# A change to a kernel

A Trainium2 kernel in raw Bass. Each change is traced through the code before it is run; then its result is given, and at the end why.

## The inputs

From the reference program:

~~~python
kernel_name = 'mk_conv_seq_d2_conv_nchw512_0d2925'
_drawn_inputs = setup_inputs
def setup_inputs(seed: int = 0):
    np.random.seed(seed)
    _w = jnp.asarray
    def _rec_inputs():
        import jax
        import jax.numpy as jnp
        _gk = jax.random.key(seed)
        x = 7.22e-05 + 1 * jax.random.normal(jax.random.fold_in(_gk, 1), (4, 512, 64, 64), jnp.float32)
        return x
    x = _rec_inputs()
    def _L0_conv_setup():
        import jax, jax.numpy as jnp
        import numpy as np
        B, C, H, W = (4, 512, 64, 64)
        CI = C // 4
        key = jax.random.key(seed)
        ks = jax.random.split(key, 9)
        s = 1.0 / np.sqrt(C)
        si = 1.0 / np.sqrt(CI)
        return {'x': jax.random.normal(ks[0], (B, C, H, W), dtype=jnp.float32), 'wq': jax.random.uniform(ks[1], (CI, C), jnp.float32, -s, s), 'bq': jax.random.uniform(ks[2], (CI,), jnp.float32, -s, s), 'wk': jax.random.uniform(ks[3], (CI, C), jnp.float32, -s, s), 'bk': jax.random.uniform(ks[4], (CI,), jnp.float32, -s, s), 'wv': jax.random.uniform(ks[5], (CI, C), jnp.float32, -s, s), 'bv': jax.random.uniform(ks[6], (CI,), jnp.float32, -s, s), 'wo': jax.random.uniform(ks[7], (C, CI), jnp.float32, -si, si), 'bo': jax.random.uniform(ks[8], (C,), jnp.float32, -si, si)}
    _L0_conv_all = _L0_conv_setup()
    _L0_conv_in = {k: v for k, v in _L0_conv_all.items() if k in ('wq', 'bq', 'wk', 'bk', 'wv', 'bv', 'wo', 'bo', )}
    del _L0_conv_all
    def _L1_conv_setup():
        import jax, jax.numpy as jnp
        import numpy as np
        CB = 4
        CD = 128
        key = jax.random.key(seed)
        kx, kw = jax.random.split(key)
        x = jax.random.normal(kx, (8, 512, 128, 128), dtype=jnp.float32)
        wc = jax.random.normal(kw, (CB, CD, CD), dtype=jnp.float32) * 0.02
        return {'x': x, 'wc': wc}
    _L1_conv_all = _L1_conv_setup()
    _L1_conv_in = {k: v for k, v in _L1_conv_all.items() if k in ('wc', )}
    del _L1_conv_all
    return {
        "x": x,
        "L0_conv_wq": _L0_conv_in["wq"],
        "L0_conv_bq": _L0_conv_in["bq"],
        "L0_conv_wk": _L0_conv_in["wk"],
        "L0_conv_bk": _L0_conv_in["bk"],
        "L0_conv_wv": _L0_conv_in["wv"],
        "L0_conv_bv": _L0_conv_in["bv"],
        "L0_conv_wo": _L0_conv_in["wo"],
        "L0_conv_bo": _L0_conv_in["bo"],
        "L1_conv_wc": _L1_conv_in["wc"],
    }
def setup_inputs(seed=0):
    import zlib
    import numpy as np
    out = dict(_drawn_inputs(seed))
    spreads = {}
    factors = {'L0_conv_bq': 4.046, 'L0_conv_bk': 8.0, 'L0_conv_bv': 3.607}
    for name, (base, spread) in spreads.items():
        noise = np.random.default_rng([zlib.crc32(name.encode()), seed]).standard_normal(out[name].shape)
        drawn = base * np.exp(spread * noise) if base else spread * noise
        out[name] = jnp.asarray(drawn.astype(out[name].dtype))
    for name, factor in factors.items():
        out[name] = (out[name] * factor).astype(out[name].dtype)
    return out
~~~

## The kernel

This version passes the check below. Lines that stand in the diff are not repeated here, as marked.

~~~python
import concourse.bass as bass
from concourse import mybir
from contextlib import ExitStack
def attention_conv_kernel(nc: bass.Bass, x: bass.AP, wq: bass.AP, bq: bass.AP, wk: bass.AP,
                          bk: bass.AP, wv: bass.AP, bv: bass.AP, wo: bass.AP, bo: bass.AP,
                          wc: bass.AP, out: bass.AP):
    fp32 = mybir.dt.float32
    fp32r = mybir.dt.float32r
    ALU = mybir.AluOpType
    ACT = mybir.ActivationFunctionType
    AX = mybir.AxisListType
    B, C, H, W = x.shape
    N = H * W
    P = 128
    CT = C // P
    QC = 512
    CHUNKS = N // QC
# ... lines 18 to 24 stand in the diff
    with ctx:
        def sb(name, shape, dt=fp32):
# ... lines 27 to 88 stand in the diff
        s_ready = sem("s_ready")
        s_saved = sem("s_saved")
# ... lines 91 to 110 stand in the diff
        block = ctx.enter_context(nc.Block())
        @block.sync
        def _(sp):
# ... lines 114 to 170 stand in the diff
                if n:
                    pe.wait_ge(setup_saved, n)
                for c in range(CT):
# ... lines 174 to 241 stand in the diff
                    if ahead:
# ... lines 243 to 283 stand in the diff
                queries(g0 + 1)
# ... lines 285 to 346 stand in the diff
            pool.memset(ident[:, :], 0.0).then_inc(ident_zero, 1)
# ... lines 348 to 363 stand in the diff
                add = dve.tensor_tensor(M_sb[:, g, :], M_sb[:, g, :], ident[:, :], ALU.add)
# ... lines 365 to 391 stand in the diff
                                         in1=q_hi[:, :].bitcast(fp32), op0=ALU.add,
                                         op1=ALU.subtract).then_inc(q_lo_done, 1)
            def running_max(p, h, g):
                if h == 0:
                    dve.wait_ge(s_saved, PAIRS * g + p + 1)
                tile = s_sb[:, p, h, :]
                if p == 0 and h == 0:
                    dve.tensor_copy(max_ps[:, :], tile).then_inc(max_done, 1)
                    return
# ... lines 401 to 447 stand in the diff
                        running_max(p, h, g0)
# ... lines 449 to 457 stand in the diff
    import numpy as _np
    import concourse.bacc as _bacc
    from concourse import mybir as _mybir
    from concourse.bass_utils import run_bass_kernel_spmd as _run
    nc = _bacc.Bacc("TRN2", target_bir_lowering=False, num_devices=1)
    arrays, args = {}, []
    for name in _INS:
        a = _np.ascontiguousarray(inputs[name])
        arrays[f"in_{name}_dram"] = a
        args.append(nc.dram_tensor(f"in_{name}_dram", a.shape, _mybir.dt.from_np(a.dtype),
                                   kind="ExternalInput").ap())
    shape = tuple(inputs["x"].shape)
    out = nc.dram_tensor("out_dram", shape, _mybir.dt.float32, kind="ExternalOutput").ap()
    attention_conv_kernel(nc, *args, out)
    r = _run(nc, [arrays], core_ids=[0])
    return r.results[0]["out_dram"]
~~~

## The check

Each version is built for the chip and then run in the instruction-level simulator with its race detector on. The run must end, and the outputs must be finite and agree with the reference within bounds. A version can fail by a data race, a semaphore race, a deadlock, NaN or inf, wrong values, a read of memory that it has not written, or a refusal by the build. The simulator fills memory that was never written with NaN and refuses most reads of bytes that still belong to an earlier tile.

## Change 1, to the kernel above

~~~diff
--- before.py
+++ after.py
@@ -18,7 +18,8 @@
     PAIRS = N // P // 2
     PT = QC // P
     RING = 4
-    assert wq.shape[0] == P and wc.shape[1] == P and CHUNKS % 2 == 0
+    SPLIT_AT = PAIRS - 6
+    assert wq.shape[0] == P and wc.shape[1] == P and PAIRS == 2 * CHUNKS and PAIRS >= 8
     x_v = x.rearrange("b (c p) h w -> p b c (h w)", p=P)
     out_v = out.rearrange("b (c p) h w -> p b c (h w)", p=P)
     ctx = ExitStack()
@@ -27,62 +28,75 @@
             return ctx.enter_context(nc.sbuf_tensor(name, shape, dt))
         def sem(name):
             return ctx.enter_context(nc.semaphore(name))
-        w_nat = sb("w_nat", [P, 3, C])
-        wT = sb("wT", [P, 3, CT, P])
-        wo_sb = sb("wo_sb", [P, CT, P])
+        wT_hi = sb("wT_hi", [P, 3, CT, P], fp32r)
+        wT_lo = sb("wT_lo", [P, 3, CT, P], fp32r)
         M_sb = sb("M_sb", [P, CT, P])
         woM = sb("woM", [P, CT, P])
         bq_c = sb("bq_c", [P, 1])
         bk_c = sb("bk_c", [P, 1])
-        bv_row = sb("bv_row", [1, P])
-        bv_all = sb("bv_all", [P, P])
+        bv_c = sb("bv_c", [P, 1])
         bo_c = sb("bo_c", [P, CT])
-        boM = sb("boM", [P, CT])
+        y_bias = sb("y_bias", [P, CT])
         ident = sb("ident", [P, P])
         ones = sb("ones", [P, P])
-        x_a = sb("x_a", [P, CT, QC])
-        x_b = sb("x_b", [P, CT, QC])
+        s_sb = sb("s_sb", [P, PAIRS, 2, QC])
+        w_nat = s_sb[:, 0:2, :, :].rearrange("p a b n -> p (a b) n")
+        wo_nat = s_sb[:, 2, 0, :].rearrange("p (g c) -> p g c", g=CT)
+        x_raw = sb("x_raw", [P, CT, QC])
+        xs_hi = sb("xs_hi", [P, CT, QC], fp32r)
+        xs_lo = sb("xs_lo", [P, CT, QC], fp32r)
         k_hi = sb("k_hi", [P, N], fp32r)
         k_lo = sb("k_lo", [P, N], fp32r)
-        v_sb = sb("v_sb", [P, N // P, P])
+        v_nat = sb("v_nat", [P, PAIRS, P])
+        v_hi = sb("v_hi", [P, PAIRS, P], fp32r)
+        v_lo = sb("v_lo", [P, PAIRS, P], fp32r)
         q_hi = sb("q_hi", [P, QC], fp32r)
         q_lo = sb("q_lo", [P, QC], fp32r)
-        s_sb = sb("s_sb", [P, PAIRS, 2, QC])
-        p_sb = sb("p_sb", [P, RING, 2, QC])
+        p_nat = sb("p_nat", [P, RING, QC])
+        p_hi = sb("p_hi", [P, RING, QC], fp32r)
+        p_lo = sb("p_lo", [P, RING, QC], fp32r)
         max_sb = sb("max_sb", [P, QC])
         max_col = sb("max_col", [P, PT])
-        max_diag = sb("max_diag", [P, PT, P])
         max_all = sb("max_all", [P, QC])
         sum_sb = sb("sum_sb", [P, QC])
+        sum2_sb = sb("sum2_sb", [P, QC])
+        rsum_col = sb("rsum_col", [P, PT])
         rsum_all = sb("rsum_all", [P, QC])
+        diag = sb("diag", [P, PT, P])
         a_sb = sb("a_sb", [P, QC])
-        y_sb = sb("y_sb", [P, CT, QC])
         def bank(name, shape):
             return ctx.enter_context(nc.psum_tensor(name, shape, fp32))
         s_ps = bank("s_ps", [P, 2, 2, QC])
         pv_ps = bank("pv_ps", [P, QC])
-        maxb_ps = bank("maxb_ps", [P, QC])
+        p_ps = bank("p_ps", [P, QC])
         sum_ps = bank("sum_ps", [P, QC])
         max_ps = bank("max_ps", [P, QC])
         q_ps = s_ps[:, 0, 0, :]
         y_ps = [s_ps[:, 0, 1, :], s_ps[:, 1, 0, :], s_ps[:, 1, 1, :], s_ps[:, 0, 0, :]]
         max_t = max_ps[:, :].rearrange("p (k j) -> p k j", k=PT)
+        diag_row = diag[:, :, :].rearrange("p k j -> p (k j)")
         w_loaded = sem("w_loaded")
         consts_ready = sem("consts_ready")
         ident_zero = sem("ident_zero")
         m_ready = sem("m_ready")
         setup_ps = sem("setup_ps")
+        setup_hi = sem("setup_hi")
         setup_saved = sem("setup_saved")
-        xkv_a = sem("xkv_a")
-        xkv_b = sem("xkv_b")
+        xkv_loaded = sem("xkv_loaded")
         xq_loaded = sem("xq_loaded")
         xy_loaded = sem("xy_loaded")
         y_stored = sem("y_stored")
+        xkv_hi = sem("xkv_hi")
+        xkv_lo = sem("xkv_lo")
+        xkv_used = sem("xkv_used")
         k_ready = sem("k_ready")
         k_hi_done = sem("k_hi_done")
         k_lo_done = sem("k_lo_done")
-        v_ready = sem("v_ready")
-        v_saved = sem("v_saved")
+        v_hi_done = sem("v_hi_done")
+        v_lo_done = sem("v_lo_done")
+        v_nat_done = sem("v_nat_done")
+        xq_hi = sem("xq_hi")
+        xq_lo = sem("xq_lo")
         q_ready = sem("q_ready")
         q_hi_done = sem("q_hi_done")
         q_lo_done = sem("q_lo_done")
@@ -91,20 +105,25 @@
         max_done = sem("max_done")
         maxt_ready = sem("maxt_ready")
         maxcol_done = sem("maxcol_done")
-        diag_done = sem("diag_done")
+        maxdiag_done = sem("maxdiag_done")
         maxb_ready = sem("maxb_ready")
         maxb_saved = sem("maxb_saved")
         sub_done = sem("sub_done")
-        exp_done = sem("exp_done")
+        expn_done = sem("expn_done")
+        exps_done = sem("exps_done")
+        p_lo_done = sem("p_lo_done")
         pv_done = sem("pv_done")
         sum_done = sem("sum_done")
-        sumb_ready = sem("sumb_ready")
-        rsum_done = sem("rsum_done")
+        sum2_done = sem("sum2_done")
+        sumc_ready = sem("sumc_ready")
+        rsumcol_done = sem("rsumcol_done")
+        rsumdiag_done = sem("rsumdiag_done")
+        rsumb_ready = sem("rsumb_ready")
+        rsum_saved = sem("rsum_saved")
         a_done = sem("a_done")
-        yx_done = sem("yx_done")
         y_ready = sem("y_ready")
         y_saved = sem("y_saved")
-        SETUP_STEPS = 3 + 1 + CT + 1
+        SETUP_STEPS = 3 + CT + 1
         LOADS = 5 + 3 + CT
         LAST = PAIRS - 1
         START = 1
@@ -114,57 +133,59 @@
             sp.sem_inc(y_stored, START)
             for n, w in enumerate((wq, wk, wv)):
                 sp.dma_start(w_nat[:, n, :], w).then_inc(w_loaded, 16)
-            sp.dma_start(wo_sb[:, :, :], wo.rearrange("(g p) c -> p g c", p=P)).then_inc(w_loaded, 16)
+            sp.dma_start(wo_nat, wo.rearrange("(g p) c -> p g c", p=P)).then_inc(w_loaded, 16)
             sp.dma_start(M_sb[:, :, :], wc.rearrange("g j k -> j g k")).then_inc(w_loaded, 16)
-            sp.dma_start(bq_c[:, :], bq.rearrange("(p a) -> p a", a=1)).then_inc(w_loaded, 16)
-            sp.dma_start(bk_c[:, :], bk.rearrange("(p a) -> p a", a=1)).then_inc(w_loaded, 16)
-            sp.dma_start(bv_row[:, :], bv.rearrange("(a p) -> a p", a=1)).then_inc(w_loaded, 16)
+            for column, bias in ((bq_c, bq), (bk_c, bk), (bv_c, bv)):
+                sp.dma_start(column[:, :], bias.rearrange("(p a) -> p a", a=1)).then_inc(w_loaded, 16)
             for g in range(CT):
                 sp.dma_start(bo_c[:, g:g + 1], bo[g * P:(g + 1) * P].rearrange("(p a) -> p a", a=1))\
                   .then_inc(w_loaded, 16)
             def x_chunk(b, t):
                 return x_v[:, bass.ds(b, 1), :, bass.ds(t * QC, QC)].rearrange("p a c n -> p (a c) n")
-            def load_q(b, t, g):
-                if g is not None:
-                    sp.wait_ge(q_ready, START + g)
-                sp.dma_start(x_a[:, :, :], x_chunk(b, t)).then_inc(xq_loaded, 16)
-            def load_y(b, t, g):
-                if g is not None:
-                    sp.wait_ge(yx_done, START + g)
-                sp.dma_start(x_b[:, :, :], x_chunk(b, t)).then_inc(xy_loaded, 16)
+            def load_kv(b, n):
+                sp.dma_start(s_sb[:, 2 * n:2 * n + 2, :, :].rearrange("p a b n -> p (a b) n"),
+                             x_chunk(b, n)).then_inc(xkv_loaded, 16)
+            def load_q(b, t):
+                sp.dma_start(x_raw[:, :, :], x_chunk(b, t)).then_inc(xq_loaded, 16)
+            def load_y(b, t):
+                sp.dma_start(x_raw[:, :, :], x_chunk(b, t)).then_inc(xy_loaded, 16)
             def store(b, t, g):
                 sp.wait_ge(y_saved, START + CT * (g + 1))
                 sp.dma_start(out_v[:, bass.ds(b, 1), :, bass.ds(t * QC, QC)]
-                             .rearrange("p a c n -> p (a c) n"), y_sb[:, :, :]).then_inc(y_stored, 16)
-            with sp.Fori(0, B) as b:
+                             .rearrange("p a c n -> p (a c) n"), x_raw[:, :, :]).then_inc(y_stored, 16)
+            def image(b, last):
                 g0 = b * CHUNKS
-                sp.wait_ge(q_ready, START + g0)
-                sp.dma_start(x_a[:, :, :], x_chunk(b, 0)).then_inc(xkv_a, 16)
-                sp.wait_ge(yx_done, START + g0)
-                sp.dma_start(x_b[:, :, :], x_chunk(b, 1)).then_inc(xkv_b, 16)
-                for n in range(2, CHUNKS, 2):
-                    sp.wait_ge(v_ready, g0 + n - 1)
-                    sp.dma_start(x_a[:, :, :], x_chunk(b, n)).then_inc(xkv_a, 16)
-                    sp.wait_ge(v_ready, g0 + n)
-                    sp.dma_start(x_b[:, :, :], x_chunk(b, n + 1)).then_inc(xkv_b, 16)
-                sp.wait_ge(v_ready, g0 + CHUNKS - 1)
-                load_q(b, 0, None)
-                sp.wait_ge(v_ready, g0 + CHUNKS)
-                load_y(b, 0, None)
-                load_q(b, 1, g0 + 1)
+                sp.wait_ge(y_stored, START + 16 * g0)
+                load_q(b, 0)
+                sp.wait_ge(xq_lo, CT * (g0 + 1))
+                load_q(b, 1)
                 with sp.Fori(0, CHUNKS - 2) as t:
                     g = g0 + t
-                    load_q(b, t + 2, g + 2)
-                    load_y(b, t + 1, g + 1)
+                    sp.wait_ge(xq_lo, CT * (g + 2))
+                    sp.wait_ge(y_stored, START + 16 * g)
+                    load_q(b, t + 2)
+                    sp.wait_ge(xq_lo, CT * (g + 3))
+                    load_y(b, t)
                     store(b, t, g)
-                load_y(b, CHUNKS - 1, g0 + CHUNKS - 1)
-                store(b, CHUNKS - 2, g0 + CHUNKS - 2)
-                store(b, CHUNKS - 1, g0 + CHUNKS - 1)
+                for t in range(CHUNKS - 2, CHUNKS):
+                    g = g0 + t
+                    sp.wait_ge(y_stored, START + 16 * g)
+                    load_y(b, t)
+                    if t == CHUNKS - 1 and not last:
+                        for n in range(CHUNKS):
+                            sp.wait_ge(exps_done, PAIRS * g + 2 * n + 2)
+                            load_kv(b + 1, n)
+                    store(b, t, g)
+            sp.wait_ge(setup_saved, SETUP_STEPS)
+            for n in range(CHUNKS):
+                load_kv(0, n)
+            with sp.Fori(0, B - 1) as b:
+                image(b, False)
+            image(B - 1, True)
             sp.wait_ge(y_stored, START + 16 * B * CHUNKS)
         @block.tensor
         def _(pe):
             pe.sem_inc(q_ready, START)
-            pe.sem_inc(yx_done, START)
             pe.wait_ge(w_loaded, 16 * LOADS)
             pe.wait_ge(consts_ready, 2)
             for n in range(3):
@@ -174,68 +195,91 @@
                     mm = pe.transpose(max_ps[:, c * P:(c + 1) * P], w_nat[:, n, c * P:(c + 1) * P],
                                       ident[:, :])
                 mm.then_inc(setup_ps, 1)
-            pe.wait_ge(setup_saved, 3)
-            pe.matmul(max_ps[:, 0:P], ones[0:1, :], bv_row[:, :], start=True, stop=True)\
-              .then_inc(setup_ps, 1)
             pe.wait_ge(m_ready, 1)
             for g in range(CT):
-                pe.wait_ge(setup_saved, 4 + g)
-                pe.matmul(max_ps[:, 0:P], wo_sb[:, g, :], M_sb[:, g, :], start=True, stop=True)\
+                pe.wait_ge(setup_saved, 3 + g)
+                pe.matmul(max_ps[:, 0:P], wo_nat[:, g, :], M_sb[:, g, :], start=True, stop=True)\
                   .then_inc(setup_ps, 1)
-            pe.wait_ge(setup_saved, 4 + CT)
+            pe.wait_ge(setup_saved, 3 + CT)
             for g in range(CT):
-                mm = pe.matmul(max_ps[:, g:g + 1], M_sb[:, g, :], bo_c[:, g:g + 1], start=True, stop=True)
+                pe.matmul(max_ps[:, g:g + 1], woM[:, g, :], bv_c[:, :], start=True, stop=False)
+                mm = pe.matmul(max_ps[:, g:g + 1], M_sb[:, g, :], bo_c[:, g:g + 1],
+                               start=False, stop=True)
             mm.then_inc(setup_ps, 1)
             pe.wait_ge(setup_saved, SETUP_STEPS)
-            def keys_values(u, n, xs):
-                pe.wait_ge(k_lo_done, START + n)
-                for c in range(CT):
-                    mm = pe.matmul(s_ps[:, u, 0, :], wT[:, 1, c, :], xs[:, c, :],
-                                   start=(c == 0), stop=(c == CT - 1))
-                mm.then_inc(k_ready, 1)
-                pe.wait_ge(v_saved, START + n)
-                for k in range(PT):
-                    for c in range(CT):
-                        mm = pe.matmul(s_ps[:, u, 1, k * P:(k + 1) * P], xs[:, c, k * P:(k + 1) * P],
-                                       wT[:, 2, c, :], start=(c == 0), stop=(c == CT - 1))
-                mm.then_inc(v_ready, 1)
+            def split_product(o, a_lo, a_hi, b_lo, b_hi, start, stop, **more):
+                pe.matmul(o, a_lo, b_hi, start=start, stop=False, **more)
+                pe.matmul(o, a_hi, b_lo, start=False, stop=False, **more)
+                return pe.matmul(o, a_hi, b_hi, start=False, stop=stop, **more)
+            def keys_values(t, n):
+                u = t % 2
+                if t >= 2:
+                    pe.wait_ge(k_lo_done, n - 1)
+                    pe.wait_ge(v_lo_done, n - 1)
+                    pe.wait_ge(v_nat_done, n - 1)
+                for c in range(CT):
+                    pe.wait_ge(xkv_lo, CT * n + c + 1)
+                    x_lo, x_hi = xs_lo[:, c, :], xs_hi[:, c, :]
+                    mm = split_product(s_ps[:, u, 0, :], wT_lo[:, 1, c, :], wT_hi[:, 1, c, :], x_lo, x_hi,
+                                       start=(c == 0), stop=(c == CT - 1))
+                    if c == CT - 1:
+                        mm.then_inc(k_ready, 1)
+                    for k in range(PT):
+                        block_k = slice(k * P, (k + 1) * P)
+                        mm = split_product(s_ps[:, u, 1, block_k], x_lo[:, block_k], x_hi[:, block_k],
+                                           wT_lo[:, 2, c, :], wT_hi[:, 2, c, :],
+                                           start=(c == 0 and k == 0), stop=(c == CT - 1),
+                                           skip_group_check=True)
+                    mm.then_inc(xkv_used, 1)
             def queries(g):
-                pe.wait_ge(xq_loaded, 16 * (g + 1))
-                for c in range(CT):
-                    mm = pe.matmul(q_ps, wT[:, 0, c, :], x_a[:, c, :], start=(c == 0), stop=(c == CT - 1))
+                for c in range(CT):
+                    pe.wait_ge(xq_lo, CT * g + c + 1)
+                    mm = split_product(q_ps, wT_lo[:, 0, c, :], wT_hi[:, 0, c, :], xs_lo[:, c, :],
+                                       xs_hi[:, c, :], start=(c == 0), stop=(c == CT - 1))
                 mm.then_inc(q_ready, 1)
             def scores(p, g):
                 if p >= 2:
                     pe.wait_ge(s_saved, PAIRS * g + p - 1)
                 for h in range(2):
-                    key = (2 * p + h) * P
-                    o = s_ps[:, p % 2, h, :]
-                    pe.matmul(o, k_lo[:, key:key + P], q_hi[:, :], start=True, stop=False)
-                    pe.matmul(o, k_hi[:, key:key + P], q_lo[:, :], start=False, stop=False)
-                    mm = pe.matmul(o, k_hi[:, key:key + P], q_hi[:, :], start=False, stop=True)
+                    keys = slice((2 * p + h) * P, (2 * p + h + 1) * P)
+                    mm = split_product(s_ps[:, p % 2, h, :], k_lo[:, keys], k_hi[:, keys],
+                                       q_lo[:, :], q_hi[:, :], start=True, stop=True)
                 mm.then_inc(s_ready, 1)
             def values(p, g):
-                pe.wait_ge(exp_done, PAIRS * g + p + 1)
-                for h in range(2):
-                    mm = pe.matmul(pv_ps[:, :], v_sb[:, 2 * p + h, :], p_sb[:, p % RING, h, :],
-                                   start=(p == 0 and h == 0), stop=(p == LAST and h == 1))
-                mm.then_inc(pv_done, 1)
+                r = p % RING
+                pe.wait_ge(expn_done, PAIRS * g + p + 1)
+                pe.matmul(pv_ps[:, :], v_nat[:, p, :], p_nat[:, r, :], start=(p == 0), stop=False)
+                pe.wait_ge(p_lo_done, PAIRS * g + p + 1)
+                split_product(pv_ps[:, :], v_lo[:, p, :], v_hi[:, p, :], p_lo[:, r, :], p_hi[:, r, :],
+                              start=False, stop=(p == LAST)).then_inc(pv_done, 1)
             def max_transpose(g):
                 pe.wait_ge(max_done, 2 * PAIRS * (g + 1))
                 for k in range(PT):
                     mm = pe.transpose(max_t[:, k, :], max_sb[:, k * P:(k + 1) * P], ident[:, :])
                 mm.then_inc(maxt_ready, 1)
             def max_broadcast(g):
-                pe.wait_ge(diag_done, g + 1)
-                pe.matmul(maxb_ps[:, :], ones[:, :], max_diag[:, :, :].rearrange("p k j -> p (k j)"),
-                          start=True, stop=True).then_inc(maxb_ready, 1)
-            def sum_broadcast(g):
-                pe.wait_ge(sum_done, 2 * PAIRS * (g + 1))
-                pe.matmul(sum_ps[:, :], ones[:, :], sum_sb[:, :], start=True, stop=True)\
-                  .then_inc(sumb_ready, 1)
-            def chunk(g, ahead, project):
+                pe.wait_ge(maxdiag_done, g + 1)
+                pe.matmul(max_ps[:, :], ones[:, :], diag_row, start=True, stop=True)\
+                  .then_inc(maxb_ready, 1)
+            def sum_columns(g):
+                pe.wait_ge(sum_done, PAIRS * (g + 1))
+                pe.wait_ge(sum2_done, PAIRS * (g + 1))
+                for k in range(PT):
+                    queries_k = slice(k * P, (k + 1) * P)
+                    pe.matmul(sum_ps[:, k:k + 1], sum_sb[:, queries_k], ones[:, 0:1],
+                              start=True, stop=False)
+                    mm = pe.matmul(sum_ps[:, k:k + 1], sum2_sb[:, queries_k], ones[:, 0:1],
+                                   start=False, stop=True)
+                mm.then_inc(sumc_ready, 1)
+            def rsum_broadcast(g):
+                pe.wait_ge(rsumdiag_done, g + 1)
+                pe.matmul(sum_ps[:, :], ones[:, :], diag_row, start=True, stop=True)\
+                  .then_inc(rsumb_ready, 1)
+            def chunk(g, ahead, project, renew):
                 if ahead:
                     pe.wait_ge(q_lo_done, g + 2)
+                    pe.wait_ge(y_saved, START + CT * g)
+                elif renew:
                     pe.wait_ge(y_saved, START + CT * g)
                 pe.wait_ge(a_done, START + g)
                 for p in range(PAIRS):
@@ -243,41 +287,44 @@
                         scores(p, g + 1)
                     if p:
                         values(p - 1, g)
+                        if renew and p % 2 == 0:
+                            keys_values(p // 2 - 1, g + 1 + p // 2 - 1)
                 if project:
                     pe.wait_ge(s_saved, PAIRS * (g + 2) - 1)
                     queries(g + 2)
                 values(LAST, g)
                 if ahead:
                     max_transpose(g + 1)
-                sum_broadcast(g)
+                sum_columns(g)
+                if renew:
+                    keys_values(CHUNKS - 1, g + CHUNKS)
+                    pe.wait_ge(k_lo_done, g + 1 + CHUNKS)
+                    pe.wait_ge(v_lo_done, g + 1 + CHUNKS)
+                    pe.wait_ge(v_nat_done, g + 1 + CHUNKS)
+                if ahead:
+                    pe.wait_ge(s_saved, PAIRS * (g + 2))
                 pe.wait_ge(xy_loaded, 16 * (g + 1))
-                if ahead:
-                    pe.wait_ge(s_saved, PAIRS * (g + 2))
-                pe.matmul(y_ps[0], M_sb[:, 0, :], x_b[:, 0, :], start=True, stop=False)
+                pe.matmul(y_ps[0], M_sb[:, 0, :], x_raw[:, 0, :], start=True, stop=False)
                 if ahead:
                     max_broadcast(g + 1)
+                pe.matmul(y_ps[1], M_sb[:, 1, :], x_raw[:, 1, :], start=True, stop=False)
+                rsum_broadcast(g)
                 if project:
                     pe.wait_ge(q_lo_done, g + 3)
-                for c in range(1, CT):
-                    mm = pe.matmul(y_ps[c], M_sb[:, c, :], x_b[:, c, :], start=True, stop=False)
-                mm.then_inc(yx_done, 1)
+                for c in range(2, CT):
+                    pe.matmul(y_ps[c], M_sb[:, c, :], x_raw[:, c, :], start=True, stop=False)
                 pe.wait_ge(a_done, START + g + 1)
                 for c in range(CT):
                     pe.matmul(y_ps[c], woM[:, c, :], a_sb[:, :], start=False, stop=True)\
                       .then_inc(y_ready, 1)
-            with pe.Fori(0, B) as b:
+            def image(b, last):
                 g0 = b * CHUNKS
-                with pe.Fori(0, CHUNKS // 2) as i:
-                    n = g0 + 2 * i
-                    pe.wait_ge(y_saved, START + CT * g0)
-                    pe.wait_ge(xkv_a, (b * (CHUNKS // 2) + i + 1) * 16)
-                    keys_values(0, n, x_a)
-                    pe.wait_ge(xkv_b, (b * (CHUNKS // 2) + i + 1) * 16)
-                    keys_values(1, n + 1, x_b)
-                pe.wait_ge(k_lo_done, START + g0 + CHUNKS)
-                pe.wait_ge(v_saved, START + g0 + CHUNKS)
+                pe.wait_ge(k_lo_done, g0 + CHUNKS)
+                pe.wait_ge(y_saved, START + CT * g0)
                 queries(g0)
                 pe.wait_ge(q_lo_done, g0 + 1)
+                pe.wait_ge(v_lo_done, g0 + CHUNKS)
+                pe.wait_ge(v_nat_done, g0 + CHUNKS)
                 for p in range(PAIRS):
                     scores(p, g0)
                 pe.wait_ge(s_saved, PAIRS * (g0 + 1) - 1)
@@ -285,62 +332,111 @@
                 max_transpose(g0)
                 max_broadcast(g0)
                 with pe.Fori(0, CHUNKS - 2) as t:
-                    chunk(g0 + t, True, True)
-                chunk(g0 + CHUNKS - 2, True, False)
-                chunk(g0 + CHUNKS - 1, False, False)
+                    chunk(g0 + t, True, True, False)
+                chunk(g0 + CHUNKS - 2, True, False, False)
+                chunk(g0 + CHUNKS - 1, False, False, not last)
+            for t in range(CHUNKS):
+                keys_values(t, t)
+            with pe.Fori(0, B - 1) as b:
+                image(b, False)
+            image(B - 1, True)
         @block.scalar
         def _(act):
             act.sem_inc(y_saved, START)
-            def keys(u, n, i):
+            def split_x_kv(t, n):
+                act.wait_ge(xkv_loaded, 16 * (n + 1))
+                for c in range(CT):
+                    if t:
+                        act.wait_ge(xkv_used, CT * (n - 1) + c + 1)
+                    act.activation(xs_hi[:, c, :], s_sb[:, 2 * t + c // 2, c % 2, :], ACT.Copy)\
+                       .then_inc(xkv_hi, 1)
+            def keys_values(t, n):
+                u = t % 2
                 act.wait_ge(k_ready, n + 1)
-                act.activation(k_hi[:, bass.ds((2 * i + u) * QC, QC)], s_ps[:, u, 0, :], ACT.Identity,
+                act.activation(k_hi[:, t * QC:(t + 1) * QC], s_ps[:, u, 0, :], ACT.Identity,
                                bias=bk_c[:, :]).then_inc(k_hi_done, 1)
+                v_blocks = s_ps[:, u, 1, :].rearrange("p (a h c) -> p a h c", h=2, c=P)
+                act.wait_ge(xkv_used, CT * (n + 1))
+                act.activation(v_hi[:, 2 * t:2 * t + 2, :], v_blocks[:, :, 1, :], ACT.Copy)\
+                   .then_inc(v_hi_done, 1)
+                act.activation(v_nat[:, 2 * t:2 * t + 2, :], v_blocks[:, :, 0, :], ACT.Copy)\
+                   .then_inc(v_nat_done, 1)
+            def split_x(c, g):
+                act.wait_ge(xq_loaded, 16 * (g + 1))
+                act.activation(xs_hi[:, c, :], x_raw[:, c, :], ACT.Copy).then_inc(xq_hi, 1)
             def queries(g):
                 act.wait_ge(q_ready, START + g + 1)
                 act.activation(q_hi[:, :], q_ps, ACT.Identity, bias=bq_c[:, :]).then_inc(q_hi_done, 1)
             def scores(p, g, over=None):
                 act.wait_ge(s_ready, PAIRS * g + p + 1)
                 if over is not None:
-                    act.wait_ge(exp_done, PAIRS * over + p + 1)
+                    act.wait_ge(exps_done, PAIRS * over + p + 1)
                 act.activation(s_sb[:, p, :, :], s_ps[:, p % 2, :, :], ACT.Copy).then_inc(s_saved, 1)
-            def exps(p, g):
+            def exp_whole(p, g):
                 act.wait_ge(sub_done, PAIRS * g + p + 1)
                 if p >= RING:
                     act.wait_ge(pv_done, PAIRS * g + p - RING + 1)
-                    act.wait_ge(sum_done, 2 * (PAIRS * g + p - RING + 1))
-                act.activation(p_sb[:, p % RING, :, :], s_sb[:, p, :, :], ACT.Exp).then_inc(exp_done, 1)
+                    act.wait_ge(sum_done, PAIRS * g + p - RING + 1)
+                act.activation(p_nat[:, p % RING, :], s_sb[:, p, 0, :], ACT.Exp).then_inc(expn_done, 1)
+            def exp_split(p, g):
+                act.activation(p_hi[:, p % RING, :], s_sb[:, p, 1, :], ACT.Exp)
+                if p:
+                    act.wait_ge(sum2_done, PAIRS * g + p)
+                act.activation(p_ps[:, :], s_sb[:, p, 1, :], ACT.Exp).then_inc(exps_done, 1)
             def max_broadcast(g):
                 act.wait_ge(maxb_ready, g + 1)
-                act.activation(max_all[:, :], maxb_ps[:, :], ACT.Copy).then_inc(maxb_saved, 1)
-            def chunk(g, ahead, project):
+                act.activation(max_all[:, :], max_ps[:, :], ACT.Copy).then_inc(maxb_saved, 1)
+            def chunk(g, ahead, project, renew):
                 for p in range(PAIRS):
-                    exps(p, g)
-                    if ahead:
-                        scores(p, g + 1, over=g)
+                    exp_whole(p, g)
+                    if ahead and p:
+                        scores(p - 1, g + 1, over=g)
+                    exp_split(p, g)
+                    if project and SPLIT_AT <= p < SPLIT_AT + CT:
+                        split_x(p - SPLIT_AT, g + 2)
+                    if renew and p % 2 == 1:
+                        t = p // 2
+                        if t:
+                            keys_values(t - 1, g + 1 + t - 1)
+                        split_x_kv(t, g + 1 + t)
+                if ahead:
+                    scores(LAST, g + 1, over=g)
                 if project:
                     queries(g + 2)
+                if renew:
+                    keys_values(CHUNKS - 1, g + CHUNKS)
                 if ahead:
                     max_broadcast(g + 1)
-                act.wait_ge(y_stored, START + 16 * g)
+                act.wait_ge(rsumb_ready, g + 1)
+                act.activation(rsum_all[:, :], sum_ps[:, :], ACT.Copy).then_inc(rsum_saved, 1)
                 for c in range(CT):
                     act.wait_ge(y_ready, CT * g + c + 1)
-                    act.activation(y_sb[:, c, :], y_ps[c], ACT.Gelu, bias=boM[:, c:c + 1])\
+                    act.activation(x_raw[:, c, :], y_ps[c], ACT.Gelu, bias=y_bias[:, c:c + 1])\
                        .then_inc(y_saved, 1)
-            act.wait_ge(setup_saved, SETUP_STEPS)
-            with act.Fori(0, B) as b:
+            def image(b, last):
                 g0 = b * CHUNKS
-                with act.Fori(0, CHUNKS // 2) as i:
-                    keys(0, g0 + 2 * i, i)
-                    keys(1, g0 + 2 * i + 1, i)
+                for c in range(CT):
+                    split_x(c, g0)
                 queries(g0)
                 for p in range(PAIRS):
                     scores(p, g0)
+                    if p < CT:
+                        split_x(p, g0 + 1)
                 queries(g0 + 1)
                 max_broadcast(g0)
                 with act.Fori(0, CHUNKS - 2) as t:
-                    chunk(g0 + t, True, True)
-                chunk(g0 + CHUNKS - 2, True, False)
-                chunk(g0 + CHUNKS - 1, False, False)
+                    chunk(g0 + t, True, True, False)
+                chunk(g0 + CHUNKS - 2, True, False, False)
+                chunk(g0 + CHUNKS - 1, False, False, not last)
+            act.wait_ge(setup_saved, SETUP_STEPS)
+            for t in range(CHUNKS):
+                split_x_kv(t, t)
+                if t:
+                    keys_values(t - 1, t - 1)
+            keys_values(CHUNKS - 1, CHUNKS - 1)
+            with act.Fori(0, B - 1) as b:
+                image(b, False)
+            image(B - 1, True)
         @block.gpsimd
         def _(pool):
             pool.memset(ones[:, :], 1.0).then_inc(consts_ready, 1)
@@ -348,16 +444,30 @@
             pool.wait_ge(ident_zero, 1)
             pool.affine_select(out=ident[:, :], in_=ident[:, :], compare_op=ALU.not_equal, fill=1.0,
                                base=0, pattern=[[-1, P]], channel_multiplier=1).then_inc(consts_ready, 1)
-            with pool.Fori(0, B * CHUNKS) as g:
+            def split_x(c, g):
+                pool.wait_ge(xq_hi, CT * g + c + 1)
+                pool.tensor_tensor(xs_lo[:, c, :], x_raw[:, c, :], xs_hi[:, c, :].bitcast(fp32),
+                                   ALU.subtract).then_inc(xq_lo, 1)
+            def chunk(g, project):
                 pool.wait_ge(maxb_saved, g + 1)
                 for p in range(PAIRS):
                     pool.tensor_tensor(s_sb[:, p, :, :], s_sb[:, p, :, :],
                                        max_all[:, None, :].broadcast_to([P, 2, QC]), ALU.subtract)\
                         .then_inc(sub_done, 1)
+                    if project and SPLIT_AT <= p < SPLIT_AT + CT:
+                        split_x(p - SPLIT_AT, g + 2)
+            with pool.Fori(0, B) as b:
+                g0 = b * CHUNKS
+                for g in (g0, g0 + 1):
+                    for c in range(CT):
+                        split_x(c, g)
+                with pool.Fori(0, CHUNKS - 2) as t:
+                    chunk(g0 + t, True)
+                chunk(g0 + CHUNKS - 2, False)
+                chunk(g0 + CHUNKS - 1, False)
         @block.vector
         def _(dve):
-            for free in (k_lo_done, v_saved, a_done):
-                dve.sem_inc(free, START)
+            dve.sem_inc(a_done, START)
             dve.wait_ge(consts_ready, 2)
             dve.wait_ge(w_loaded, 16 * LOADS)
             for g in range(CT):
@@ -365,27 +475,34 @@
             add.then_inc(m_ready, 1)
             for n in range(3):
                 dve.wait_ge(setup_ps, n + 1)
-                dve.tensor_copy(wT[:, n, :, :].rearrange("p c o -> p (c o)"), max_ps[:, :])\
-                   .then_inc(setup_saved, 1)
-            dve.wait_ge(setup_ps, 4)
-            dve.tensor_copy(bv_all[:, :], max_ps[:, 0:P]).then_inc(setup_saved, 1)
+                hi = wT_hi[:, n, :, :].rearrange("p c o -> p (c o)")
+                dve.tensor_copy(hi, max_ps[:, :]).then_inc(setup_hi, 1)
+                dve.wait_ge(setup_hi, n + 1)
+                dve.tensor_tensor(wT_lo[:, n, :, :].rearrange("p c o -> p (c o)"), max_ps[:, :],
+                                  hi.bitcast(fp32), ALU.subtract).then_inc(setup_saved, 1)
             for g in range(CT):
-                dve.wait_ge(setup_ps, 5 + g)
+                dve.wait_ge(setup_ps, 4 + g)
                 dve.tensor_copy(woM[:, g, :], max_ps[:, 0:P]).then_inc(setup_saved, 1)
-            dve.wait_ge(setup_ps, 5 + CT)
-            dve.tensor_copy(boM[:, :], max_ps[:, 0:CT]).then_inc(setup_saved, 1)
-            dve.wait_ge(setup_saved, SETUP_STEPS)
-            def keys(u, n, i):
+            dve.wait_ge(setup_ps, 4 + CT)
+            dve.tensor_copy(y_bias[:, :], max_ps[:, 0:CT]).then_inc(setup_saved, 1)
+            def split_x_kv(t, n):
+                for c in range(CT):
+                    dve.wait_ge(xkv_hi, CT * n + c + 1)
+                    dve.tensor_tensor(xs_lo[:, c, :], s_sb[:, 2 * t + c // 2, c % 2, :],
+                                      xs_hi[:, c, :].bitcast(fp32), ALU.subtract).then_inc(xkv_lo, 1)
+            def keys_values(t, n):
+                u = t % 2
                 dve.wait_ge(k_hi_done, n + 1)
-                cols = bass.ds((2 * i + u) * QC, QC)
+                cols = slice(t * QC, (t + 1) * QC)
                 dve.scalar_tensor_tensor(out=k_lo[:, cols], in0=s_ps[:, u, 0, :], scalar=bk_c[:, :],
                                          in1=k_hi[:, cols].bitcast(fp32), op0=ALU.add,
                                          op1=ALU.subtract).then_inc(k_lo_done, 1)
-            def values(u, n, i):
-                dve.wait_ge(v_ready, n + 1)
-                dve.tensor_tensor(v_sb[:, bass.ds((2 * i + u) * PT, PT), :],
-                                  s_ps[:, u, 1, :].rearrange("p (k c) -> p k c", k=PT),
-                                  bv_all[:, None, :].broadcast_to([P, PT, P]), ALU.add).then_inc(v_saved, 1)
+                dve.wait_ge(v_hi_done, n + 1)
+                dve.wait_ge(v_nat_done, n + 1)
+                v_blocks = s_ps[:, u, 1, :].rearrange("p (a h c) -> p a h c", h=2, c=P)
+                dve.tensor_tensor(v_lo[:, 2 * t:2 * t + 2, :], v_blocks[:, :, 1, :],
+                                  v_hi[:, 2 * t:2 * t + 2, :].bitcast(fp32), ALU.subtract)\
+                   .then_inc(v_lo_done, 1)
             def queries(g):
                 dve.wait_ge(q_hi_done, g + 1)
                 dve.scalar_tensor_tensor(out=q_lo[:, :], in0=q_ps, scalar=bq_c[:, :],
@@ -401,47 +518,75 @@
                 dve.wait_ge(max_done, 2 * (PAIRS * g + p) + h)
                 to = max_sb if (p == LAST and h == 1) else max_ps
                 dve.tensor_tensor(to[:, :], tile, max_ps[:, :], ALU.max).then_inc(max_done, 1)
-            def running_sum(p, h, g):
-                if h == 0:
-                    dve.wait_ge(exp_done, PAIRS * g + p + 1)
-                tile = p_sb[:, p % RING, h, :]
-                if p == 0 and h == 0:
+            def sum_whole(p, g):
+                dve.wait_ge(expn_done, PAIRS * g + p + 1)
+                tile = p_nat[:, p % RING, :]
+                if p == 0:
                     dve.tensor_copy(sum_ps[:, :], tile).then_inc(sum_done, 1)
                     return
-                dve.wait_ge(sum_done, 2 * (PAIRS * g + p) + h)
-                to = sum_sb if (p == LAST and h == 1) else sum_ps
+                dve.wait_ge(sum_done, PAIRS * g + p)
+                to = sum_sb if p == LAST else sum_ps
                 dve.tensor_tensor(to[:, :], tile, sum_ps[:, :], ALU.add).then_inc(sum_done, 1)
+            def rest_of_split(p, g):
+                dve.wait_ge(exps_done, PAIRS * g + p + 1)
+                if p >= RING:
+                    dve.wait_ge(pv_done, PAIRS * g + p - RING + 1)
+                dve.tensor_tensor(p_lo[:, p % RING, :], p_ps[:, :], p_hi[:, p % RING, :].bitcast(fp32),
+                                  ALU.subtract).then_inc(p_lo_done, 1)
+            def sum_split(p, g):
+                if p == 0:
+                    dve.tensor_copy(sum2_sb[:, :], p_ps[:, :]).then_inc(sum2_done, 1)
+                    return
+                dve.wait_ge(sum2_done, PAIRS * g + p)
+                dve.tensor_tensor(sum2_sb[:, :], p_ps[:, :], sum2_sb[:, :], ALU.add)\
+                   .then_inc(sum2_done, 1)
+            def to_diagonal(column, done):
+                dve.tensor_tensor(diag[:, :, :], ident[:, None, :].broadcast_to([P, PT, P]),
+                                  column[:, :, None].broadcast_to([P, PT, P]), ALU.mult)\
+                   .then_inc(done, 1)
             def max_columns(g):
                 dve.wait_ge(maxt_ready, g + 1)
                 dve.tensor_reduce(max_col[:, :], max_t, AX.X, ALU.max).then_inc(maxcol_done, 1)
                 dve.wait_ge(maxcol_done, g + 1)
-                for k in range(PT):
-                    put = dve.tensor_scalar(max_diag[:, k, :], ident[:, :], max_col[:, k:k + 1], None,
-                                            ALU.mult)
-                put.then_inc(diag_done, 1)
+                to_diagonal(max_col, maxdiag_done)
+            def rsum_columns(g, ahead):
+                dve.wait_ge(sumc_ready, g + 1)
+                dve.reciprocal(rsum_col[:, :], sum_ps[:, 0:PT]).then_inc(rsumcol_done, 1)
+                dve.wait_ge(rsumcol_done, g + 1)
+                if ahead:
+                    dve.wait_ge(maxb_ready, g + 2)
+                to_diagonal(rsum_col, rsumdiag_done)
             def normalise(g):
-                dve.wait_ge(sumb_ready, g + 1)
-                dve.reciprocal(rsum_all[:, :], sum_ps[:, :]).then_inc(rsum_done, 1)
-                dve.wait_ge(rsum_done, g + 1)
+                dve.wait_ge(rsum_saved, g + 1)
                 dve.wait_ge(pv_done, PAIRS * (g + 1))
                 dve.tensor_tensor(a_sb[:, :], pv_ps[:, :], rsum_all[:, :], ALU.mult).then_inc(a_done, 1)
-            def chunk(g, ahead, project):
+            def chunk(g, ahead, project, renew):
                 for p in range(PAIRS):
-                    for h in range(2):
-                        running_sum(p, h, g)
-                        if ahead:
-                            running_max(p, h, g + 1)
+                    sum_whole(p, g)
+                    if ahead and p:
+                        running_max(p - 1, 0, g + 1)
+                    rest_of_split(p, g)
+                    if ahead and p:
+                        running_max(p - 1, 1, g + 1)
+                    sum_split(p, g)
+                    if renew and p % 2 == 1:
+                        t = p // 2
+                        if t:
+                            keys_values(t - 1, g + 1 + t - 1)
+                        split_x_kv(t, g + 1 + t)
+                if ahead:
+                    running_max(LAST, 0, g + 1)
+                    running_max(LAST, 1, g + 1)
                 if project:
                     queries(g + 2)
                 if ahead:
                     max_columns(g + 1)
+                if renew:
+                    keys_values(CHUNKS - 1, g + CHUNKS)
+                rsum_columns(g, ahead)
                 normalise(g)
-            with dve.Fori(0, B) as b:
+            def image(b, last):
                 g0 = b * CHUNKS
-                with dve.Fori(0, CHUNKS // 2) as i:
-                    for u in range(2):
-                        keys(u, g0 + 2 * i + u, i)
-                        values(u, g0 + 2 * i + u, i)
                 queries(g0)
                 for p in range(PAIRS):
                     for h in range(2):
@@ -449,9 +594,17 @@
                 queries(g0 + 1)
                 max_columns(g0)
                 with dve.Fori(0, CHUNKS - 2) as t:
-                    chunk(g0 + t, True, True)
-                chunk(g0 + CHUNKS - 2, True, False)
-                chunk(g0 + CHUNKS - 1, False, False)
+                    chunk(g0 + t, True, True, False)
+                chunk(g0 + CHUNKS - 2, True, False, False)
+                chunk(g0 + CHUNKS - 1, False, False, not last)
+            for t in range(CHUNKS):
+                split_x_kv(t, t)
+                if t:
+                    keys_values(t - 1, t - 1)
+            keys_values(CHUNKS - 1, CHUNKS - 1)
+            with dve.Fori(0, B - 1) as b:
+                image(b, False)
+            image(B - 1, True)
 _INS = ["x", "L0_conv_wq", "L0_conv_bq", "L0_conv_wk", "L0_conv_bk", "L0_conv_wv", "L0_conv_bv",
         "L0_conv_wo", "L0_conv_bo", "L1_conv_wc"]
 def kernel(**inputs):
~~~

### Trace

1. Hunks in order.
 - Sizes: `SPLIT_AT` and a new assert.
 - Buffers: split fp32r weights, x, v and p. `w_nat` and `wo_nat` become views of `s_sb`. `x_raw` replaces `x_a`, `x_b` and `y_sb`. `maxb_ps` becomes `p_ps`.
 - Semaphores: `xkv_loaded` replaces `xkv_a`/`xkv_b`, and many split and done counters are added.
 - SP: all KV loads go into `s_sb`, first before the image loop, then during the last chunk of each image.
 - PE: split products, KV renewal inside the last chunk, sum columns, reciprocal broadcast.
 - ACT: x splits, two kinds of exp, Gelu into `x_raw`.
 - Pool: `split_x`. DVE: the low parts, two sums, diagonals.

2. Shapes: N=4096, so PAIRS=16, CHUNKS=8, PT=4, SPLIT_AT=10. The assert holds (16 == 2*8).
 SBUF bytes per partition:
 - weights: wT 12288, M and woM 4096, ident and ones 1024
 - s_sb 65536; three x buffers 24576; k 32768; v 24576; q 4096; p 24576
 - max_sb and max_all 4096; two sums, rsum_all, diag and a_sb 10240
 - columns about 76

 The sum is 207948, against about 208 KiB = 212992. Some 5044 bytes remain, enough for padding of a few columns. PSUM is 4+1+1+1+1 = 8 banks, exactly full.

3. Setup. `LOADS` is 12, and the DMAs are 3+1+1+3+4 = 12, with only the total waited for. `SETUP_STEPS` = 8: three `wT_lo`, four `woM`, one `y_bias`. PE waits `3 + g`, then `3 + CT`. DVE waits `4 + g`, then 8, against increments 3+4+1 of `setup_ps`. `w_nat` and `wo_nat` are read before SP passes `sp.wait_ge(setup_saved, SETUP_STEPS)`, so the KV loads do not overwrite them early.
 The v bias is folded in as `woM^T bv`, valid because softmax weights sum to one.

4. V accumulation in one bank. Does `start=(c == 0 and k == 0)` lose a partial sum? The first matmul clears the bank's bits. Blocks 1 to 3 then find clear bits and overwrite, and later c values add. This is the idiom the Trainium skill's PSUM page allows: first_mm once per bank, groups on disjoint columns. Values come out right.

5. First KV loads. SP runs
 `for n in range(CHUNKS): load_kv(0, n)`
 with nothing between the iterations, each doing `.then_inc(xkv_loaded, 16)`. Eight DMAs are therefore in flight on one semaphore. ACT runs `split_x_kv(t, t)`, whose `act.wait_ge(xkv_loaded, 16 * (n + 1))` asks for 16 at n=0, 32 at n=1 and so on.
 Can 16 be reached before load 0 has landed? Each load spreads over 16 SDMA engines, each posting +1 on its own. Engine 0 may post for loads 0 and 1 while engine 15 has posted none; 15 engines from load 0 plus one from load 1 make 16. The Trainium skill's DMA page ("Why a DMA increments its semaphore by 16 and not by 1") describes just this case and asks for one semaphore per in-flight slot. No SP wait separates the loads, since `xkv_used` is waited on by ACT only. The wait for 16 can be met by different increments, and only the last, for 128, is sound. This suspicion stays open and is a finding.

6. Are the renewal loads the same? There SP does `sp.wait_ge(exps_done, PAIRS * g + 2 * n + 2)` before load n. ACT at p=2t+1 finishes `exp_split` and then waits for `xkv_loaded` of t before any later exp. Load n+1 needs exps_done 2n+4, which follows that wait. Those loads run one at a time.
 `xq_loaded` is serial through `xq_lo`, and `xy_loaded` through `y_stored`.

7. `x_raw` reuse, g=0. load_q(0) is followed by the wait for xq_lo 4, then load_q(1). In the loop, xq_lo 8 and y_stored 1 precede load_q(2); xq_lo 12 precedes load_y(0). Gelu writes `x_raw[:, c]` after `y_ready`, which follows PE's read of the same c. The next load_q waits for y_stored 17. At t=6, load_y waits for y_stored START+16*6. Ordered.

8. `xs_hi`/`xs_lo` reuse. KV step t waits for `xkv_used` of CT*(n-1)+c+1. The first query split comes after ACT's `keys_values(7)`, which waited for `xkv_used` CT*(n+1). Later query splits follow ACT's wait on `q_ready` for the previous queries. Pool writes only after `xq_hi`. Pool splits two chunks per image start and six in the loop: eight per image, matching the `xq_lo` counts.

9. Renewal of v while the last chunk reads it. PE does keys_values(0) at p=2, after values(1). ACT writes v pairs 0 and 1 after `xkv_used`, hence after that matmul stream, and matmuls complete in order. At p=14, t=6 writes pairs 12 and 13 after values(13). t=7 comes after values(15). Safe. The s_ps banks: t=0 waits for `y_saved`, and t>=2 waits for k_lo, v_lo and v_nat of n-2.

10. p path. `p_hi` has no increment of its own, but the following ACT instruction carries `exps_done`, and the ScalarE queue is strict FIFO. `p_ps` is rewritten only after `sum2_done` of p-1, which follows `rest_of_split` on DVE. The `p_nat`, `p_hi` and `p_lo` slots wait for `pv_done` of p-4. `diag` alternates: the reciprocal use waits for `maxb_ready` g+2, and the next max use follows `rsum_saved`.

11. Deadlock, middle chunk, p=5. PE scores(5) needs pair 3 saved, which ACT does at iteration 4. values(4) needs p_lo of 4, from DVE after exps 4. ACT's exp_split(5) needs sum2 of pair 4, and DVE reaches that after running_max(3), saved at ACT iteration 4. No cycle. In the last chunk, SP's KV loads need exps only, and load_y precedes them.

12. Operands. The new Pool subtract touches SBUF only. DVE operations take one PSUM input each. The split matmuls pair fp32r with fp32r, and the whole ones pair fp32 with fp32.

13. Weighing. Data flow, banks and counts hold everywhere else. The one fault is step 5: partial counts of a semaphore shared by eight unordered DMAs. Whether the detector treats same-queue DMAs as ordered is the remaining doubt; the Trainium skill says they are not. The forecast is a semaphore race at ACT's first `xkv_loaded` waits.

Verdict before the run: it fails with a semaphore race (chance of passing: 32 in 100).

### Result

The version failed with a semaphore race.

~~~text
SemaphoreRace: Activation (I-3410) waits for semaphore $107 xkv_loaded >= 16, which can be met by SP (I-66) (incremented it to 16) and also by SP (I-73) (incremented it to 128): on hardware the wait may pass after either.
~~~

## Trying a fix

Step 5 of the trace found this fault. `I-66` raising `xkv_loaded` to 16 and `I-73` raising it to 128 are the first and last of SP's eight opening loads. The repair must land each load before issuing the next; the renewal loads already do so.

~~~diff
--- before.py
+++ after.py
@@ -179,4 +179,6 @@
             sp.wait_ge(setup_saved, SETUP_STEPS)
             for n in range(CHUNKS):
+                if n:
+                    sp.wait_ge(xkv_loaded, 16 * n)
                 load_kv(0, n)
             with sp.Fori(0, B - 1) as b:
~~~

Load n is now issued only after all 16 * n earlier increments, so its own increments are ordered after those that the ACT wait for 16 * n counts. SP waits only for its own DMAs, so no cycle arises, and no buffer or total count changes. The first renewal load follows the ACT wait for 128. The remaining risk is a fault that the first message hid, in numerics or buffer reuse; a recount of the main handshakes showed none. Chance of passing: 83 in 100.

The patched version passed the check.

The run confirms that a wait for `16 * n` before each opening load removes the race, and that no other fault shows in the simulator; the patched version was not run on a chip. The patch cures the fault: each ACT total now stands for landed loads. It gives up the overlap among the eight opening loads. One semaphore per load, with ACT waiting on that load's own, would keep it, so it is not true that the repair must land each load before issuing the next.

## Why change 1 failed

The deciding rule is on the DMA page of the Trainium skill. A DMA's +16 is made of engine completions that finish independently, so with several DMAs in flight on one semaphore an intermediate total names no DMA. Later increments are safe once they are ordered after the wait, or after the increments that the wait counts.

The kernel before the change used `xkv_a` and `xkv_b`, each reload within an image held back by `v_ready`.

A run of the failing version on a chip could be harmed: ACT and DVE could split `s_sb` bytes not yet landed. The page reports such stale reads on trn2; this kernel was not run there.

The trace in hindsight. Step 5 decided it, with its 15 + 1 = 16 example; both hold on recount. Step 6 rightly separates the renewal loads, which `exps_done` serialises.

False, but harmless to the verdict: step 8's "KV step t waits for `xkv_used` of CT*(n-1)+c+1". The code has `if t:`, so t=0 has no such wait. In a renewal, ACT's earlier wait on `q_ready` for the image's last query projection covers that reuse; at the first image nothing has used the buffers. Step 12's "DVE operations take one PSUM input each" should be at most one, since `split_x_kv` and `to_diagonal` take none. Step 1's KV loads "during the last chunk of each image" leave out the last image, where `not last` is false. Step 10 leaves out that its `sum2_done` and `pv_done` waits start only at p=1 and p=RING; before that, the waits at the end of the previous chunk cover the reuse.

The doubt in step 13, whether the detector orders DMAs of one queue, is settled: it did not order these. The patched version leaves alone the waits closed in steps 7, 9, 10 and 11, so its pass supports those steps, in the simulator only.

To carry over. When a change turns paced DMA loads into a burst on one semaphore, check every wait below the burst's final total. Where there is such a wait, either raise it to that total, or give the loads separate semaphores, or order the increments that it does not count after the wait or after those that it counts, for example by a wait between issues.
